# A change to a kernel

A Trainium2 kernel in raw Bass. Each change is traced through the code before it is run; then its result is given, and at the end why.

## The inputs

From the reference program:

~~~python
kernel_name = 'mk_decoder_postln_d4_seqx_r4_945b3a'
~~~

The reference program's inputs, by name, type and shape:

~~~text
x: float32 [16, 128, 256]
ctx_1024: float32 [16, 128, 256]
L0_attn_qkv_w: float32 [256, 768]
L0_attn_qkv_b: float32 [768]
L0_attn_out_w: float32 [256, 256]
L0_attn_out_b: float32 [256]
L0_attn_proj: float32 [16, 16, 64]
L0_xattn_Wq: float32 [256, 256]
L0_xattn_Wk: float32 [256, 256]
L0_xattn_Wv: float32 [256, 256]
L0_ffn_ln1_w: float32 [256]
L0_ffn_ln1_b: float32 [256]
L0_ffn_in_proj_w: float32 [768, 256]
L0_ffn_in_proj_b: float32 [768]
L0_ffn_out_proj_w: float32 [256, 256]
L0_ffn_out_proj_b: float32 [256]
L0_ffn_ln2_w: float32 [256]
L0_ffn_ln2_b: float32 [256]
L0_ffn_router_w: float32 [8, 256]
L0_ffn_w1: float32 [8, 256, 512]
L0_ffn_w2: float32 [8, 512, 256]
L1_attn_norm_w: float32 [256]
L1_attn_Wq: float32 [256, 256]
L1_attn_Wk: float32 [256, 128]
L1_attn_Wv: float32 [256, 128]
L1_attn_Wo: float32 [256, 256]
L1_attn_gate: float32 []
L1_attn_log_temperature: float32 []
L1_xattn_w: float32 [1, 1, 256]
L1_xattn_u: float32 [1, 1, 256]
L1_ffn_wr: float32 [256]
L1_ffn_br: float32 []
L1_ffn_W1: float32 [8, 256, 1024]
L1_ffn_b1: float32 [8, 1024]
L1_ffn_W2: float32 [8, 1024, 256]
L1_ffn_b2: float32 [8, 256]
L2_attn_qkv_w: float32 [256, 768]
L2_attn_c1: float32 []
L2_attn_c2: float32 []
L2_attn_conv1_w: float32 [4, 1, 3]
L2_attn_gn_g: float32 [4]
L2_attn_gn_b: float32 [4]
L2_attn_conv2_w: float32 [1, 4, 3]
L2_attn_conv2_b: float32 [1]
L2_attn_ch_w1: float32 [256, 64]
L2_attn_ch_b1: float32 [64]
L2_attn_ch_w2: float32 [64, 256]
L2_attn_ch_b2: float32 [256]
L2_attn_proj_w: float32 [256, 256]
L2_attn_proj_b: float32 [256]
L2_xattn_Wq: float32 [256, 256]
L2_xattn_bq: float32 [256]
L2_xattn_Wk: float32 [256, 256]
L2_xattn_bk: float32 [256]
L2_xattn_Wv: float32 [256, 256]
L2_xattn_bv: float32 [256]
L2_xattn_Wo: float32 [256, 256]
L2_xattn_bo: float32 [256]
L2_ffn_router_w: float32 [8, 256]
L2_ffn_router_bias: float32 [8]
L2_ffn_sw1: float32 [256, 512]
L2_ffn_sw3: float32 [256, 512]
L2_ffn_sw2: float32 [512, 256]
L2_ffn_ew1: float32 [8, 256, 256]
L2_ffn_ew2: float32 [8, 256, 256]
L3_attn_in_proj_w: float32 [1024, 256]
L3_attn_conv_w: float32 [512, 1, 4]
L3_attn_conv_b: float32 [512]
L3_attn_x_proj_w: float32 [544, 512]
L3_attn_dt_proj_w: float32 [512, 512]
L3_attn_dt_proj_b: float32 [512]
L3_attn_A_log: float32 [512, 16]
L3_attn_D: float32 [512]
L3_attn_out_proj_w: float32 [256, 512]
L3_ffn_k0: bool [512, 1024]
L3_ffn_k1: bool [1024, 1024]
L3_ffn_k2: bool [1024, 256]
L3_ffn_s0: float32 []
L3_ffn_s1: float32 []
L3_ffn_s2: float32 []
~~~

## The kernel

This version passes the check below. Parts that the changes do not touch are left out, as marked.

~~~python
from contextlib import ExitStack
import concourse.bass as bass
from concourse import mybir
F32 = mybir.dt.float32
BF16 = mybir.dt.bfloat16
I32 = mybir.dt.int32
U8 = mybir.dt.uint8
ALU = mybir.AluOpType
ACT = mybir.ActivationFunctionType
AX_X = mybir.AxisListType.X
P = 128
NB = 4
D = 256
# ... lines 14 to 21 left out
EXPERTS = 8
SEQUENCES = 16
GROUPS = 4
ROWS = SEQUENCES * P
# ... lines 26 to 28 left out
SPARE_ROWS = tile_count(2) * TILE
PAIR_DONE = [2, 2, 4, 4]
class Chain:
    def __init__(self, eng, sem):
        self.eng, self.sem, self.n = eng, sem, 0
    def step(self, ins):
        self.n += 1
        ins.then_inc(self.sem, 1)
    def settle(self):
        self.eng.wait_ge(self.sem, self.n)
# ... lines 39 to 41 left out
class Net:
    def __init__(self, nc, cx, params, cols, consts):
        self.nc, self.cx, self.params, self.cols = nc, cx, params, cols
        def sb(name, shape, dt=F32):
            return cx.enter_context(nc.sbuf_tensor(name, shape, dt))
        self.x_all = sb("x_tokens", [P, SEQUENCES, D])
        self.xT_all = sb("x_features", [P, GROUPS, FT, T])
        self.ctx_room = [sb(f"ctx_tokens{i}", [P, NB, D]) for i in range(2)]
        self.r = sb("residual_sum", [P, NB, D])
        self.stats = sb("ln_stats", [P, NB, 6])
        self.mv = sb("ln_mean_var", [P, NB, 2])
        self.var = sb("ln_var_eps", [P, NB])
        self.rvar = sb("ln_inverse_var", [P, NB])
        self.rstd = sb("ln_rstd", [P, NB])
# ... lines 56 to 58 left out
        self.ident = sb("identity", [P, P])
# ... lines 60 to 65 left out
        self.before = sb("earlier_expert", [P, EXPERTS * EXPERTS])
# ... lines 67 to 69 left out
        self.tile_no = sb("tile_numbers", [P, tile_count(2)])
        self.later_block = sb("not_first_block", [P, EXPERTS * SEQUENCES])
# ... lines 72 to 79 stand in the diff
        self.xT = self.xT_all[:, g, :, :]
        self.ctxT = self.ctxT_all[:, g, :, :]
        self.ctx = self.ctx_room[g % 2]
        self.group = g
    def scratch(self, sub):
# ... lines 85 to 91 stand in the diff
        self.nc.all_engine_barrier(sems_to_clear=range(min(nums), max(nums) + 1))
    def weights(self, sub):
        self.stage = sub
        room, at = PLACES[sub]
# ... lines 96 to 104 left out
def transposes(pe, net, src, banks, done, src_ready=None, before=0):
# ... lines 106 to 112 left out
def project(pe, out, w, src, m, start=True, stop=True):
    k = w.shape[1]
    for f in range(k):
        mm = pe.matmul(out, w[:, f, m * P:(m + 1) * P], src[:, f, :], start=start and f == 0,
                       stop=stop and f == k - 1)
# ... lines 118 to 121 left out
        mm = pe.matmul(out, srcT[:, f, seq(b)], w[:, f, :], start=start and f == 0,
                       stop=stop and f == k - 1)
# ... lines 124 to 126 left out
class Finish:
    def __init__(self, net, signals, banks=(0, 1)):
        self.net, self.banks = net, banks
        self.var_ready, self.rstd_ready, self.x_ready, self.xT_in_psum = signals
    def run_dve(self, dve, chain, add, g=0):
        net, nc = self.net, self.net.nc
# ... lines 133 to 147 left out
    def run_act(self, act, g=0):
        net, nc = self.net, self.net.nc
# ... lines 150 to 156 left out
    def run_pe(self, pe, g=0):
        net = self.net
        if net.turn_next:
            if g:
                pe.wait_ge(net.xT_taken, 2 * g)
            transposes(pe, net, net.x, self.banks, self.xT_in_psum, self.x_ready, NB * g)
def load_table(net, func):
    net.table_loads += 1
    at = net.table_loads % 8
# ... lines 166 to 176 left out
    for _ in range(3):
        chain(nc.vector.tensor_tensor(room, out, out, ALU.mult))
        chain(nc.vector.scalar_tensor_tensor(out=room, in0=room, scalar=-0.5, in1=of, op0=ALU.mult, op1=ALU.mult))
        chain(nc.vector.scalar_tensor_tensor(out=out, in0=room, scalar=1.5, in1=out, op0=ALU.add, op1=ALU.mult))
class Norms:
    def __init__(self, net, sb, name, rstd_ready):
        self.net, self.rstd_ready = net, rstd_ready
        self.stats, self.mv = sb(name + "_stats", [P, SEQUENCES, 6]), sb(name + "_mean_var", [P, SEQUENCES, 2])
        self.var, self.rstd, self.room = (sb(name + n, [P, SEQUENCES]) for n in ("_var", "_rstd", "_room"))
    def take(self, chain, n, src):
        chain.step(self.net.nc.vector.bn_stats(self.stats[:, n, :], src))
    def root(self, chain, g):
        nc, of = self.net.nc, slice(NB * g, NB * (g + 1))
# ... lines 190 to 196 left out
    def normalise(self, engine, wait, n, out, src, done):
        wait(self.rstd_ready, n // NB + 1)
        engine.tensor_scalar(out, src, self.mv[:, n, 0:1], self.rstd[:, n:n + 1], ALU.subtract,
                             ALU.mult).then_inc(done, 1)
class Heads16:
    SIDE = (5, 6, 7)
    STEPS = SEQUENCES + 5
    def __init__(self, net, sub, signals, masked, scale, first, pieces, by_act, steps=STEPS):
        self.STEPS = steps
        self.net, self.masked, self.scale, self.first, self.pieces = net, masked, scale, first, pieces
# ... lines 207 to 216 left out
        sb = net.scratch(sub)
# ... lines 218 to 230 left out
    def run_pool(self):
        nc, more = self.net.nc, self.values[1]
        nc.gpsimd.memset(more[:, :, :, DH], 1.0).then_inc(self.ones_ready, 1)
        nc.gpsimd.memset(more[:, :, :, DH + 1:SLOT], 0.0).then_inc(self.ones_ready, 1)
# ... lines 235 to 254 left out
        net, done = self.net, 0
# ... lines 256 to 310 left out
    def run_act(self, act, take, rest=None):
# ... lines 312 to 335 left out
    def run_dve(self, dve, chain, take, rest, between=None):
        net, nc = self.net, self.net.nc
# ... lines 338 to 392 left out
        mm = pe.matmul(out[0:EXPERTS, :], router[:, f, :], xT[:, f, :], start=f == 0, stop=f == FT - 1)
# ... lines 394 to 396 left out
        mm = pe.transpose(out[:, b * EXPERTS:(b + 1) * EXPERTS], rows[0:EXPERTS, seq(b)],
                          net.ident[0:EXPERTS, 0:EXPERTS])
# ... lines 399 to 401 left out
    kind, of = (("x", g - 2), ("c", g - 1), ("y", g - 1), ("", -1))[b]
# ... lines 403 to 407 left out
    def __init__(self, net, sb):
        self.net = net
        self.decay, self.bonus = sb("decay", [P, FT]), sb("bonus", [P, FT])
        self.decays = sb("decays", [P, FT, NB * PAD])
        self.ek, self.ekv = sb("exp_k", [P, NB, PAD]), sb("exp_k_v", [P, NB, PAD])
        self.scans = sb("scans", [P, 4, NB, PAD])
        self.out = sb("quotient", [P, T])
# ... lines 415 to 425 left out
    def run_sp(self, sp, n):
        g, f = divmod(n, FT)
        sp.wait_ge(self.out_ready, n - self.units[0] + 1)
        sp.dma_start(self.net.wkv[g][:, f * T:(f + 1) * T], self.out[:]).then_inc(self.net.wkv_stored, 16)
# ... lines 430 to 461 left out
        data = src[:].rearrange("p b t -> p (b t)")
        mult = self.decays[:, n % FT, :]
# ... lines 464 to 473 left out
        nc, f, at = self.net.nc, n % FT, n - self.units[0]
# ... lines 475 to 502 left out
    def __init__(self, net, banks, signals, order, by_act):
        self.net, self.banks, self.by_act = net, banks, by_act
        self.filled, self.taken_act, self.taken_dve = signals
        self.number = {p: n for n, p in enumerate(order)}
        self.act_upto, self.dve_upto = [], []
        for p in order:
            self.act_upto.append((self.act_upto or [0])[-1] + by_act(p))
            self.dve_upto.append((self.dve_upto or [0])[-1] + (not by_act(p)))
# ... lines 511 to 538 left out
        of = (("x", (k - 8) // 2), ("y", (k - 4) // 2)) if k % 2 == 0 else (("v", k // 2 + 1), ("c", (k - 3) // 2))
# ... lines 540 to 544 left out
        sb = net.scratch(sub)
# ... lines 546 to 786 left out
        added, rstd_ready, x_ready, dve_steps = sig[14:18]
# ... lines 788 to 801 left out
                def store(g):
                    sp.wait_ge(x_ready, NB * (g + 1))
                    net.store_group(sp, g)
# ... lines 805 to 826 left out
                def take(src, kind, g, i):
                    if kind == "k":
                        return nc.scalar.activation(heads.kT[g % 2][:, i, :], src, ACT.Relu,
                                                    bias=w["one_rows"][:, 0:1])
                    return nc.scalar.activation(heads.qT[g % 2][:, i, :], src, ACT.Relu)
# ... lines 832 to 838 left out
                def take(src, kind, g, i):
                    return nc.vector.tensor_scalar(heads.v_heads(g, i),
                                                   src.rearrange("p (b h d) -> p b h d", b=2, h=NH),
                                                   0.0, None, ALU.max)
# ... lines 843 to 874 left out
        h_root, h_ready, xb_ready, x1_ready, base_ready, rstd_ready, x_ready, dve_steps = sig[14:22]
# ... lines 876 to 878 left out
        route = net.routing
# ... lines 880 to 887 left out
        sb = net.scratch(sub)
# ... lines 889 to 892 left out
        before, after = Norms(net, sb, "h", h_root), Norms(net, sb, "x", rstd_ready)
# ... lines 894 to 898 left out
            def _(sp):
                prefetch(sp)
# ... lines 901 to 1075 left out
    shape = [P, n, EXPERTS, EXPERTS]
# ... lines 1077 to 1094 left out
class Routing:
    def __init__(self, net, sb, name, top_k):
        self.net, self.top_k, self.cols = net, top_k, EXPERT_COLS[name]
        self.tiles = tile_count(top_k)
# ... lines 1099 to 1102 left out
        self.slot = [sb(f"slot{k}", [P, SEQUENCES]) for k in range(top_k)]
        self.slot_no = [sb(f"slot_number{k}", [P, SEQUENCES], I32) for k in range(top_k)]
        self.weight = [sb(f"slot_gate{k}", [P, SEQUENCES]) for k in range(top_k)]
# ... lines 1106 to 1116 left out
        self.rounds = {}
# ... lines 1118 to 1131 left out
        mm = pe.matmul(bank[:, 0:n], self.net.ones[:], flat(self.sofar[:, of, :]), start=False, stop=True)
# ... lines 1133 to 1135 left out
    def take_dve(self, bank, of):
        nc, m = self.net.nc, of.stop - of.start
        ins = nc.vector.tensor_tensor(self.rank[:, of, :],
                                      bank[:, 0:m * EXPERTS].rearrange("p (b e) -> p b e", b=m),
                                      self.net.slot0[:].unsqueeze(1).broadcast_to([P, m, EXPERTS]), ALU.add)
        if of.stop == SEQUENCES:
            ins = nc.vector.tensor_copy(self.counts[:], bank[:, m * EXPERTS:(m + 1) * EXPERTS])
        return ins
# ... lines 1144 to 1167 left out
    def table_dve(self, chain):
        net, nc = self.net, self.net.nc
# ... lines 1170 to 1177 left out
        shape = [P, self.tiles, EXPERTS]
# ... lines 1179 to 1192 left out
        net, nc = self.net, self.net.nc
# ... lines 1194 to 1201 left out
class Sparse:
    XT, HIDDEN, OUT = (0, 1), (2, 3, 4, 7), (5, 6)
    def __init__(self, net, sub, name, signals, routing, n_hidden, func, rooms, scale=None, bias=False):
        top_k = routing.top_k
        self.net, self.name, self.top_k, self.n, self.func = net, name, top_k, n_hidden, func
        self.rooms, self.x_rooms, self.scale, self.bias = rooms, min(rooms, 4), scale, bias
        self.tiles = tile_count(top_k)
        (self.xT_in_psum, self.xT_ready, self.hidden_in_psum, self.hidden_ready, self.out_in_psum,
         self.out_ready) = signals[4:10]
        self.stored, self.x_loaded, self.w_loaded = signals[10:12], signals[12:16], signals[16:16 + rooms]
        self.scattered, self.gathered = net.scattered, net.gathered
        self.rows_moved = routing.rows_moved
        self.cols = EXPERT_COLS[name]
        self.slot_no, self.weight, self.table = routing.slot_no, routing.weight, routing.table
        sb = net.scratch(sub)
        self.xt = [sb(f"tile_x{i}", [P, 2, D]) for i in range(self.x_rooms)]
        room = sb("tile_weights", [P, max(rooms * self.cols, top_k * SEQUENCES * D)])
        self.w = [room[:, i * self.cols:(i + 1) * self.cols] for i in range(rooms)]
        self.rows = [tiles(room[:, k * SEQUENCES * D:(k + 1) * SEQUENCES * D], SEQUENCES) for k in range(top_k)]
# ... lines 1221 to 1228 left out
        at = 2 * self.n * D + m
        return self.w[t % self.rooms][:, at:at + 1]
    def b2(self, t):
        at = 2 * self.n * D + self.n
# ... lines 1233 to 1239 stand in the diff
            if t >= self.x_rooms:
# ... lines 1241 to 1245 left out
        def load_w(t):
# ... lines 1247 to 1251 left out
            sp.dma_start(self.w[t % self.rooms],
                         net.params[self.name + "_experts"][:, bass.ds(at, self.cols)]).then_inc(
# ... lines 1254 to 1261 left out
        prefetch(sp)
        for t in range(self.tiles):
            if t + early < self.tiles:
                load_x(t + early)
# ... lines 1266 to 1275 stand in the diff
                    self.rows[k][:, b, :], None, net.slots_dram,
                    bass.IndirectOffsetOnAxis(ap=self.slot_no[k][:, b:b + 1], axis=0)).then_inc(
                        self.gathered[b // NB], 16)
    def run_pe(self, pe):
        net, units = self.net, self.n // 2
# ... lines 1281 to 1319 left out
    def run_act(self, act):
        net, units = self.net, self.n // 2
# ... lines 1322 to 1335 left out
    def run_dve(self, dve):
        net, nc = self.net, self.net.nc
# ... lines 1338 to 1350 left out
        for t in range(self.tiles):
# ... lines 1352 to 1354 left out
            if t >= 2:
                dve.wait_ge(self.stored[t % 2], 16 * (t // 2))
            bank = net.banks[self.OUT[t % 2]].rearrange("p (j d) -> p j d", j=2)
            if self.bias:
                ins = nc.vector.tensor_tensor(self.y[t % 2][:], bank,
# ... lines 1360 to 1363 left out
    def add(self, dve, chain, g, base):
        net, nc = self.net, self.net.nc
        dve.wait_ge(self.gathered[g], 16 * NB * (self.rows_moved + self.top_k))
        def of(b):
            n = g * NB + b
            if self.top_k == 1:
                return nc.vector.tensor_tensor(net.r[:, b, :], base[:, n, :], self.rows[0][:, n, :], ALU.add)
            chain(nc.vector.scalar_tensor_tensor(
                out=net.r[:, b, :], in0=self.rows[0][:, n, :], scalar=self.weight[0][:, n:n + 1],
                in1=base[:, n, :], op0=ALU.mult, op1=ALU.add))
            return nc.vector.scalar_tensor_tensor(
# ... lines 1375 to 1435 stand in the diff
        for kind in members:
            for n in range(kind.start, kind.stop):
                chain.step(nc.vector.bn_aggr(self.mv[:, r, n, :], self.stats[:, r, n, :]))
        chain.settle()
        for kind in members:
# ... lines 1441 to 1444 left out
            else:
                chain(ts(self.var[:, r, kind], var[:, kind], EPS, None, ALU.add))
        of = slice(members[0].start, members[-1].stop)
        inverse_root_dve(self.net, chain, self.rstd[:, r, of], self.var[:, r, of], self.room[:, r, of])
        chain(nc.vector.scalar_tensor_tensor(out=self.shift[:, r, of], in0=mean[:, of], scalar=-1.0,
# ... lines 1450 to 1460 stand in the diff
    wq, wkv, wo = (tiles(w[n], FT) for n in ("wq", "wkv", "wo"))
    with ExitStack() as sub:
        sb = net.scratch(sub)
        temp = sb("temperature", [P, 1])
        squares = sb("squares", [P, NB, 6, HD])
        length, inverse, room = (sb(n, [P, NB, 6]) for n in ("square_sum", "inverse_length", "root_room"))
# ... lines 1467 to 1476 left out
        (hT_in_psum, hT_ready, qkv_in_psum, squares_ready, reduced, v_ready, ones_ready, unit_ready, unitT_in_psum,
         unitT_ready, scores_ready, max_ready, neg_ready, negT_in_psum, negT_ready, shifted_ready, exp_ready,
# ... lines 1479 to 1484 stand in the diff
        route.begin(route_signals)
        keys, octave, fl, above = (sb(n, [P, SEQUENCES]) for n in ("keys", "octave", "floor", "above"))
        whole = sb("whole", [P, SEQUENCES], I32)
        ROUNDS, COUNT = (slice(0, 4), slice(4, 8), slice(8, 16)), 7
        turns = Turns(net, sb, rstd_ready)
# ... lines 1490 to 1492 left out
        def x_of(g):
            return net.x_all[:, NB * g:NB * (g + 1), :]
        with nc.Block() as block:
            @block.sync
            def _(sp):
                prefetch(sp)
                for g in range(GROUPS):
                    sp.wait_ge(qkv_in_psum, NB * (g + 1))
                    sp.wait_ge(net.wkv_stored, 16 * GROUPS * FT)
                    sp.dma_start(net.xT_all[:, g, :, :].rearrange("p f t -> p (f t)"),
                                 net.wkv[g]).then_inc(wkv_loaded[g], 16)
            @block.tensor
# ... lines 1505 to 1511 stand in the diff
                        pe.wait_ge(cT_ready, 2 * (g - 1))
                    for f in range(FT):
                        for b in range(NB):
                            mm = pe.transpose(net.banks[HT[f]][:, seq(b)], x_of(g)[:, b, f * P:(f + 1) * P],
# ... lines 1516 to 1535 left out
                def four(u, lhs_tile, rhs_tile, mask, done, shift):
# ... lines 1537 to 1547 left out
                    for a in range(4):
                        b, i = 2 * u + a // 2, a % 2
                        for j in range(2):
                            rows = slice(HD * j, HD * (j + 1))
# ... lines 1552 to 1634 left out
            def _(act):
# ... lines 1636 to 1674 left out
                def normalise(g, i, kind, done):
                    turns.wait(act, i)
                    for b in range(NB):
                        nc.scalar.activation(x_of(g)[:, b, :], x_of(g)[:, b, :], ACT.Identity,
                                             scale=turns.scale(i, kind, b),
                                             bias=turns.bias(i, kind, b)).then_inc(done, 1)
                def sigmoid(g):
                    act.wait_ge(x1_ready, NB * (g + 1))
# ... lines 1683 to 1693 stand in the diff
                        take_x(g + 1)
                        take_qkv(g + 1)
# ... lines 1696 to 1701 left out
                    if g:
# ... lines 1703 to 1708 stand in the diff
                normalise(GROUPS - 1, GROUPS + 1, turns.LN2, x2_ready)
            @block.vector
# ... lines 1711 to 1718 stand in the diff
                    for b in range(NB):
                        dve.wait_ge(squares_ready, NB * g + b + 1)
                        nc.vector.reduce_sum(length[:, b, :], squares[:, b, :, :], AX_X).then_inc(reduced, 1)
                    dve.wait_ge(reduced, NB * (g + 1))
# ... lines 1723 to 1729 stand in the diff
                    for b in range(NB):
                        dve.wait_ge(v_ready, NB * g + b + 1)
                        tt(qk[:, b, :, :], net.banks[QKV[b]][:, 0:6 * HD].rearrange("p (h d) -> p h d", h=6),
                           inverse[:, b, :].unsqueeze(2).broadcast_to([P, 6, HD]),
                           ALU.mult).then_inc(unit_ready, 1)
                def maxima(g):
                    if g:
                        dve.wait_ge(negT_in_psum, g)
                    for u in range(2):
                        for j in range(2):
                            dve.wait_ge(scores_ready, 4 * g + 2 * u + j + 1)
                            nc.vector.reduce_max(mx[:, 2 * u:2 * u + 2, :, j],
                                                 net.banks[SCORES[u][j]][:].rearrange(
                                                     "p (b i k) -> p b i k", b=2, i=2),
                                                 AX_X).then_inc(max_ready, 1)
# ... lines 1745 to 1783 left out
                def choose(i):
# ... lines 1785 to 1795 left out
                    route.sofar_dve(chain, of)
                def place(i):
                    dve.wait_ge(counted, i + 1)
                    route.take_dve(net.banks[COUNT], ROUNDS[i]).then_inc(counts_taken, 1)
# ... lines 1800 to 1810 stand in the diff
                        second(g - 2)
                    if g:
                        residual(g - 1)
# ... lines 1814 to 1819 stand in the diff
                    if g == GROUPS - 1:
                        dve.wait_ge(net.ready["l1_ffn"], 16)
# ... lines 1822 to 1836 left out
                place(2)
# ... lines 1838 to 1843 stand in the diff
                    pool.wait_ge(x2_ready, of.stop)
                    route.scatter_pool(pool, net.x_all, of)
    net.end_sublayer()
def l1_ffn(net, prefetch):
    nc = net.nc
    with ExitStack() as sub:
        dve_steps = net.signals(40)[39]
        finish = Finish(net, net.signals(40)[32:36])
        experts = Sparse(net, sub, "l1_ffn", net.signals(24), net.routing, 8, ACT.Relu, rooms=3, bias=True)
        with nc.Block() as block:
            @block.sync
            def _(sp):
                experts.run_sp(sp, prefetch)
            @block.tensor
            def _(pe):
                experts.run_pe(pe)
                for g in range(GROUPS):
                    net.use(g)
                    finish.run_pe(pe, g)
            @block.scalar
            def _(act):
                experts.run_act(act)
                for g in range(GROUPS):
                    net.use(g)
                    finish.run_act(act, g)
            @block.vector
            def _(dve):
                chain = Chain(dve, dve_steps)
                experts.run_dve(dve)
                for g in range(GROUPS):
                    net.use(g)
                    finish.run_dve(dve, chain, experts.add(dve, chain, g, net.x_all), g)
            @block.gpsimd
            def _(pool):
                experts.run_pool(pool)
    net.end_sublayer()
CONV = 4
CT_ = CONV * NB
def l2_attn(net, prefetch):
# ... lines 1883 to 1886 left out
    ROWS = slice(0, CT_)
    with ExitStack() as sub:
        sb = net.scratch(sub)
# ... lines 1890 to 1893 left out
        base = sb("attn_base", [P, CONV, NB])
        rows_in = sb("rows", [CT_, P + 2])
# ... lines 1896 to 1911 left out
        finish = Finish(net, net.signals(4))
        QK, V, SMALL, CHANNEL, Y = (2, 3, 4, 5), (6, 7), 0, 1, (2, 3, 4, 5)
        small, channel = net.banks[SMALL], net.banks[CHANNEL]
        with nc.Block() as block:
            @block.sync
            def _(sp):
                prefetch(sp)
# ... lines 1919 to 1978 left out
            def _(dve):
                chain = Chain(dve, dve_steps)
                tt, ts, stt = nc.vector.tensor_tensor, nc.vector.tensor_scalar, nc.vector.scalar_tensor_tensor
# ... lines 1982 to 2058 left out
                def add(b):
                    dve.wait_ge(y_ready, b + 1)
                    return stt(out=net.r[:, b, :], in0=net.banks[Y[b]][:, 0:D], scalar=weights[:, b:b + 1],
                               in1=xb[:, b, :], op0=ALU.mult, op1=ALU.add)
                finish.run_dve(dve, chain, add)
            @block.gpsimd
            def _(pool):
                nc.gpsimd.memset(rows_in[:], 0.0)
                nc.gpsimd.memset(act_in[:], 0.0).then_inc(zeros_ready, 1)
                pool.wait_ge(net.ready["l2_attn"], 16)
                nc.gpsimd.tensor_tensor(xb[:], net.x[:], w["bo"].unsqueeze(1).broadcast_to([P, NB, D]),
                                        ALU.add).then_inc(xb_ready, 1)
# ... lines 2071 to 2077 left out
        xb_ready, rstd_ready, x_ready, dve_steps = sig[14:]
# ... lines 2079 to 2083 left out
        x_all, last = net.x_all, NB * (GROUPS - 1)
        with nc.Block() as block:
            @block.sync
            def _(sp):
                prefetch(sp)
# ... lines 2089 to 2172 left out
        sb = net.scratch(sub)
# ... lines 2174 to 2176 left out
        finish = Finish(net, net.signals(29)[25:])
        route = Routing(net, sb, "l2_ffn", 2)
        route.begin(net.signals(24)[22:])
        experts = Sparse(net, sub, "l2_ffn", net.signals(20), route, 2, ACT.Gelu, rooms=4)
# ... lines 2181 to 2186 left out
        base = tiles(net.xT_all[:].rearrange("p g f t -> p (g f t)"), SEQUENCES)
# ... lines 2188 to 2194 left out
            def _(sp):
                sp.wait_ge(table_ready, 1)
                experts.run_sp(sp, prefetch)
# ... lines 2198 to 2310 left out
            def _(pool):
                route.scatter_pool(pool, net.x_all, every)
                experts.run_pool(pool)
# ... lines 2314 to 2338 left out
        self.net, (self.in_psum, self.steps) = net, signals
        room, at = PLACES["l3_attn"]
# ... lines 2341 to 2347 left out
    def run_pe(self, pe):
        pe.wait_ge(self.net.ready["l3_attn"], 16)
        for i in range(DT_):
            for k in range(DT_):
                mm = pe.matmul(self.net.banks[self.BANKS[i]][:], self.rank[:, k, i * P:(i + 1) * P],
                               self.dt[:, k, :], start=k == 0, stop=k == DT_ - 1)
            mm.then_inc(self.in_psum, 1)
    def run_act(self, act):
        net = self.net
# ... lines 2357 to 2371 left out
        sb = net.scratch(sub)
        u = [sb(f"conv_silu{i}", [P, DT_, T]) for i in range(3)]
        zs = sb("silu_z", [P, DT_, T])
        dt = sb("step", [P, DT_, T])
# ... lines 2376 to 2399 left out
        def x_of(g):
            return net.x_all[:, g * NB:(g + 1) * NB, :]
# ... lines 2402 to 2405 left out
        def normalise(engine, wait, g, b):
            wait(rstd_ready, g + 1)
            engine.tensor_scalar(x_of(g)[:, b, :], net.r[:, b, :], net.mv[:, b, 0:1], net.rstd[:, b:b + 1],
                                 ALU.subtract, ALU.mult).then_inc(x_ready, 1)
# ... lines 2410 to 2714 left out
                def step(g, m):
                    pool.wait_ge(log_ready, g + 1)
                    pool.wait_ge(positive_ready, DT_ * g + m + 1)
                    if g:
                        pool.wait_ge(decay_ready, 2 * ((g - 1) * UNITS + STATES * (m // 2 + 1)))
                    tt(dt[:, m, :], ex[:, m, :], positive[:, m, :], ALU.add).then_inc(dt_ready, 1)
# ... lines 2721 to 2793 left out
    net.stage = "l3_xattn"
    with ExitStack() as sub:
        kv = net.scratch(sub)("kv", [P, NB, FT, D])
        kv_in_psum, kv_ready, y_ready, dve_steps = net.signals(8)[4:]
# ... lines 2798 to 2800 left out
            def _(sp):
                prefetch(sp)
# ... lines 2803 to 2815 left out
            def _(act):
                for b in range(NB):
                    act.wait_ge(kv_in_psum, b + 1)
                    nc.scalar.activation(kv[:, b, :, :].rearrange("p f d -> p (f d)"), net.banks[2 + b][:],
                                         ACT.Copy, scale=1.0 / P).then_inc(kv_ready, 1)
                finish.run_act(act)
            @block.vector
            def _(dve):
                chain = Chain(dve, dve_steps)
                def add(b):
                    dve.wait_ge(y_ready, PAIR_DONE[b])
                    return nc.vector.tensor_tensor(net.r[:, b, :], net.x[:, b, :], half(net, (6, 7), b),
                                                   ALU.add)
                finish.run_dve(dve, chain, add)
# ... lines 2830 to 2832 left out
    def __init__(self, room):
        self.high, self.middle, self.low = room
        self.each = room
def l3_ffn(net, prefetch):
    nc = net.nc
    w = net.weights("l3_ffn")
    with ExitStack() as sub:
# ... lines 2840 to 2863 left out
        with nc.Block() as block:
            @block.sync
            def _(sp):
                prefetch(sp)
                for g in range(GROUPS):
                    sp.wait_ge(finish.x_ready, NB * (g + 1))
                    net.store_out(sp, g)
# ... lines 2871 to 2949 left out
            def _(dve):
# ... lines 2951 to 2976 left out
                def output(g):
                    net.use(g)
                    def add(b):
                        dve.wait_ge(y_ready, NB * g + PAIR_DONE[b])
                        ins = nc.vector.scalar_tensor_tensor(
                            out=net.r[:, b, :], in0=half(net, Y, b), scalar=w["s2"], in1=net.x[:, b, :],
                            op0=ALU.mult, op1=ALU.add)
                        return ins
# ... lines 2985 to 3027 left out
SUBLAYERS = ["l0_attn", "l0_xattn", "l0_ffn_attention", "l0_ffn_experts", "l1_attn", "l1_ffn",
             "l2_attn", "l2_xattn", "l2_ffn", "l3_attn", "l3_xattn", "l3_ffn"]
PLACES = {"l0_attn": (0, 0), "l0_xattn": (1, 0), "l0_ffn_attention": (0, 0), "l0_ffn_experts": (1, 0),
# ... lines 3031 to 3036 left out
def decoder(nc, x, ctx, out, params, cols, consts):
    with ExitStack() as cx:
# ... lines 3039 to 3046 left out
        net.ready = {s: cx.enter_context(nc.semaphore(f"{s}_weights_ready")) for s in SUBLAYERS}
        net.ctx_ready = [cx.enter_context(nc.semaphore(f"ctx{i}_ready")) for i in range(2)]
        net.scattered = cx.enter_context(nc.semaphore("rows_scattered"))
        net.gathered = [cx.enter_context(nc.semaphore(f"rows_gathered{g}")) for g in range(GROUPS)]
# ... lines 3051 to 3054 left out
        net.x_back = [[cx.enter_context(nc.semaphore(f"x_back{i}_group{g}")) for g in range(GROUPS)]
                      for i in range(2)]
        out_stored = cx.enter_context(nc.semaphore("out_stored"))
        between = [nc.dram_tensor(f"stream{i}", x.shape, F32).ap() for i in range(2)]
        net.wkv = nc.dram_tensor("context_quotients", [GROUPS, P, FT * T], F32).ap()
        net.c_rows = nc.dram_tensor("state_outputs", [GROUPS, STATES, T], F32).ap()
        net.slots_dram = nc.dram_tensor("expert_slots", [EXPERTS * ROWS + SPARE_ROWS, D], F32).ap()
        ctx_g = ctx.rearrange("(g b) t d -> g t b d", b=NB)
        x_g = x.rearrange("(g b) t d -> g t b d", b=NB)
        def load_weights(sp, sub):
            n = sum(c for _, c in cols.get(sub, []))
            if n:
                room, at = PLACES[sub]
                sp.dma_start(net.w_room[room][:, at:at + n], params[sub]).then_inc(net.ready[sub], 16)
        def zero_slots(sp, k):
            r = ROWS if k < EXPERTS else SPARE_ROWS
            sp.wait_ge(zeros_ready, 1)
            sp.dma_start(net.slots_dram[k * ROWS:k * ROWS + r, :].rearrange("(j p) d -> p j d", p=P),
                         net.zeros[:].unsqueeze(1).broadcast_to([P, r // P, D])).then_inc(net.slots_zeroed, 16)
# ... lines 3074 to 3077 left out
        def store_group(sp, g):
            sp.dma_start(group_rows(between[0], g), net.x_all[:, g * NB:(g + 1) * NB, :]).then_inc(x_stored[0], 16)
        def load_across(sp):
            sp.wait_ge(x_stored[0], 16 * GROUPS)
            for n in range(SEQUENCES):
                sp.dma_start(net.x_all[:, n, :], across_rows(between[0], n)).then_inc(net.x_back[0][n // NB], 16)
        def store_across(sp, g):
            for n in range(g * NB, (g + 1) * NB):
                sp.dma_start(across_rows(between[1], n), net.x_all[:, n, :]).then_inc(x_stored[1], 16)
        def load_groups(sp):
            sp.wait_ge(x_stored[1], 16 * SEQUENCES)
            for g in range(GROUPS):
                sp.dma_start(net.x_all[:, g * NB:(g + 1) * NB, :], group_rows(between[1], g)).then_inc(
                    net.x_back[1][g], 16)
        def store_out(sp, g):
# ... lines 3093 to 3098 stand in the diff
                def _(sp):
                    for g in range(GROUPS):
                        sp.dma_start(net.x_all[:, g * NB:(g + 1) * NB, :], x_g[g]).then_inc(io_done, 16)
# ... lines 3102 to 3111 left out
                    for g in range(GROUPS):
                        if g >= 2:
                            sp.wait_ge(ctxT_in_psum, 2 * g - 2)
                        sp.dma_start(net.ctx_room[g % 2][:], ctx_g[g]).then_inc(net.ctx_ready[g % 2], 16)
                @block.gpsimd
                def _(pool):
                    nc.gpsimd.memset(net.zeros[:], 0.0).then_inc(zeros_ready, 1)
                    for buf in net.negmax:
                        nc.gpsimd.memset(buf[:], 0.0)
                    nc.gpsimd.memset(net.v1[:], 0.0)
                    nc.gpsimd.drain()
                    nc.gpsimd.memset(net.v1[:, :, :, DH], 1.0)
# ... lines 3124 to 3154 left out
        def run(names):
            for name in names:
                i = SUBLAYERS.index(name)
                net.turn_next = i + 1 < len(SUBLAYERS) and SUBLAYERS[i + 1] in WANTS_XT
                following = SUBLAYERS[i + 1] if i + 1 < len(SUBLAYERS) else None
                def prefetch(sp):
# ... lines 3161 to 3168 stand in the diff
                        for k in range(GROUPS, EXPERTS + 1):
                            zero_slots(sp, k)
                    if name == "l3_xattn" and g + 1 < GROUPS:
                        sp.dma_start(net.ctx_room[(g + 1) % 2][:], ctx_g[g + 1]).then_inc(
                            net.ctx_ready[(g + 1) % 2], 16)
                    elif following == "l3_xattn" and g == 0:
                        sp.dma_start(net.ctx_room[0][:], ctx_g[0]).then_inc(net.ctx_ready[0], 16)
# ... lines 3176 to 3182 left out
        def routing(scope, name, top_k):
            net.routing = Routing(net, lambda n, shape, dt=F32: scope.enter_context(
                nc.sbuf_tensor(f"{name}_route_{n}", shape, dt)), name, top_k)
        with ExitStack() as early:
            room = lambda name, shape, dt=F32: early.enter_context(nc.sbuf_tensor(name, shape, dt))
# ... lines 3188 to 3207 left out
            def _(sp):
                sp.wait_ge(out_stored, 16 * GROUPS)
def rows(a):
    import numpy as np
    k, n = a.shape
    return np.ascontiguousarray(a.reshape(k // P, P, n).transpose(1, 0, 2)).reshape(P, -1)
def spread(v):
# ... lines 3215 to 3341 left out
~~~

## The check

Each version is built for the chip and then run in the instruction-level simulator with its race detector on. The run must end, and the outputs must be finite and agree with the reference within bounds. A version can fail by a data race, a semaphore race, a deadlock, NaN or inf, wrong values, a read of memory that it has not written, or a refusal by the build. The simulator fills memory that was never written with NaN and refuses most reads of bytes that still belong to an earlier tile.

## Change 1, to the kernel above

~~~diff
--- before.py
+++ after.py
@@ -72,8 +72,8 @@
         self.w_room = [sb(f"weights{i}", [P, n]) for i, n in enumerate(cols["room"])]
         self.psum = cx.enter_context(nc.psum_tensor("bank", [P, 8, 512], F32))
         self.banks = [self.psum[:, i, :] for i in range(8)]
-        self.pool = [cx.enter_context(nc.semaphore(f"signal{i}")) for i in range(41)]
-        self.xT_taken = self.pool[40]
+        self.pool = [cx.enter_context(nc.semaphore(f"signal{i}")) for i in range(47)]
+        self.xT_taken = self.pool[46]
         self.consts = consts
     def use(self, g):
         self.x = self.x_all[:, g * NB:(g + 1) * NB, :]
@@ -85,7 +85,7 @@
         return lambda name, shape, dt=F32: sub.enter_context(
             self.nc.sbuf_tensor(f"{self.stage}{self.group}_{name}", shape, dt))
     def signals(self, n):
-        assert n <= 40
+        assert n <= 46
         return self.pool[:n]
     def end_sublayer(self):
         nums = [s.num for s in self.pool]
@@ -1233,7 +1233,7 @@
         return self.w[t % self.rooms][:, at:at + D]
     def tile_rows(self, row):
         return self.net.slots_dram[bass.ds(row, TILE), :].rearrange("(j p) d -> p j d", p=P)
-    def run_sp(self, sp, prefetch):
+    def run_sp(self, sp, prefetch, at_tile={}):
         net = self.net
         row = {}
         def load_x(t):
@@ -1266,10 +1266,14 @@
                 load_w(t + early)
             sp.wait_ge(self.out_ready, t + 1)
             sp.dma_start(self.tile_rows(row[t]), self.y[t % 2][:]).then_inc(self.stored[t % 2], 16)
+            if t in at_tile:
+                at_tile[t](sp)
+    def wait_stored(self, engine):
+        for i in range(2):
+            engine.wait_ge(self.stored[i], 16 * ((self.tiles + 1 - i) // 2))
     def run_pool(self, pool):
         net, nc = self.net, self.net.nc
-        for i in range(2):
-            pool.wait_ge(self.stored[i], 16 * ((self.tiles + 1 - i) // 2))
+        self.wait_stored(pool)
         for b in range(SEQUENCES):
             for k in range(self.top_k):
                 nc.gpsimd.indirect_dma_start(
@@ -1375,61 +1379,117 @@
                 out=net.r[:, b, :], in0=self.rows[1][:, n, :], scalar=self.weight[1][:, n:n + 1],
                 in1=net.r[:, b, :], op0=ALU.mult, op1=ALU.add)
         return of
+class Arrival:
+    def __init__(self, net, slot_no, weight, moved, rows):
+        self.net, self.slot_no, self.weight, self.moved, self.rows = net, slot_no, weight, moved, rows
+    def run_pool(self):
+        net, nc = self.net, self.net.nc
+        for n in range(SEQUENCES):
+            for k, slot_no in enumerate(self.slot_no):
+                nc.gpsimd.indirect_dma_start(
+                    self.rows(k, n), None, net.slots_dram,
+                    bass.IndirectOffsetOnAxis(ap=slot_no[:, n:n + 1], axis=0)).then_inc(net.gathered[n // NB], 16)
+    def sum_dve(self, dve, chain, out, base, n, take):
+        stt = self.net.nc.vector.scalar_tensor_tensor
+        if n % NB == 0:
+            dve.wait_ge(self.net.gathered[n // NB], 16 * NB * (self.moved + len(self.slot_no)))
+        for k, weight in enumerate(self.weight):
+            chain(stt(out=out, in0=self.rows(k, n), scalar=weight[:, n:n + 1], in1=out if k else base, op0=ALU.mult,
+                      op1=ALU.add))
+        take(out)
+PLACES_IN_BLOCK = P // SEQUENCES
+class Homes:
+    def __init__(self, net):
+        self.net = net
+        room = net.ctx_room[1][:].rearrange("p b d -> p (b d)")
+        self.slot_no = [room[:, k * SEQUENCES:(k + 1) * SEQUENCES].bitcast(I32) for k in range(2)]
+        self.weight = [room[:, k * SEQUENCES:(k + 1) * SEQUENCES] for k in range(2, 4)]
+        at = 4 * SEQUENCES
+        self.pick_seq = room[:, at:at + SEQUENCES]
+        self.keep_place = room[:, at + SEQUENCES:at + SEQUENCES + PLACES_IN_BLOCK]
+        self.spread = [room[:, P * (k + 1):P * (k + 2)] for k in range(4)]
+        self.numbers = room[:, 5 * P:5 * P + 2 * SEQUENCES]
+    def spread_dve(self, chain, sources, ready):
+        nc, by_place = self.net.nc, self.net.ident[:].rearrange("q (p s) -> q p s", s=SEQUENCES)
+        chain.step(nc.vector.reduce_sum(self.pick_seq, by_place.rearrange("q p s -> q s p"), AX_X))
+        chain(nc.vector.reduce_sum(self.keep_place, by_place, AX_X))
+        shape = [P, SEQUENCES, PLACES_IN_BLOCK]
+        for k, src in enumerate(sources):
+            nc.vector.tensor_tensor(self.spread[k].rearrange("q (n p) -> q n p", n=SEQUENCES),
+                                    src.unsqueeze(2).broadcast_to(shape),
+                                    self.keep_place.unsqueeze(1).broadcast_to(shape), ALU.mult).then_inc(ready, 1)
+    def bring_pe(self, pe, bank, ready, done):
+        pe.wait_ge(ready, 4)
+        for k in range(4):
+            mm = pe.matmul(bank[:, k * SEQUENCES:(k + 1) * SEQUENCES], self.spread[k], self.pick_seq, start=True,
+                           stop=True)
+        mm.then_inc(done, 1)
+    def take_dve(self, dve, chain, bank, done):
+        nc = self.net.nc
+        dve.wait_ge(done, 1)
+        chain(nc.vector.tensor_scalar(self.numbers, bank[:, 0:2 * SEQUENCES], 0.25, None, ALU.add))
+        for k in range(2):
+            chain.step(nc.vector.tensor_copy(self.slot_no[k], self.numbers[:, k * SEQUENCES:(k + 1) * SEQUENCES]))
+            chain.step(nc.vector.tensor_copy(self.weight[k],
+                                             bank[:, (k + 2) * SEQUENCES:(k + 3) * SEQUENCES]))
+        chain.settle()
 def l0_ffn_experts(net, prefetch):
     nc = net.nc
     w = net.weights("l0_ffn_experts")
     with ExitStack() as sub:
-        dve_steps = net.signals(40)[39]
-        finish = Finish(net, net.signals(40)[32:36])
+        dve_steps, spread_ready, brought = net.signals(40)[37:]
         experts = Sparse(net, sub, "l0_ffn_experts", net.signals(25), net.routing, 4, ACT.Gelu, rooms=4,
                          scale=(w["ln2_w"], w["ln2_b"]))
+        homes, route = Homes(net), net.routing
+        BROUGHT = net.banks[experts.OUT[0]]
+        def store(sp):
+            for g in range(GROUPS):
+                net.store_across(sp, g)
         with nc.Block() as block:
             @block.sync
             def _(sp):
-                experts.run_sp(sp, prefetch)
-                for g in range(GROUPS):
-                    sp.wait_ge(finish.x_ready, NB * (g + 1))
-                    net.store_across(sp, g)
+                experts.run_sp(sp, prefetch, {0: store, 4: net.load_groups})
+                experts.wait_stored(sp)
             @block.tensor
             def _(pe):
+                homes.bring_pe(pe, BROUGHT, spread_ready, brought)
+                pe.wait_ge(dve_steps, 8)
                 experts.run_pe(pe)
-                for g in range(GROUPS):
-                    net.use(g)
-                    finish.run_pe(pe, g)
             @block.scalar
             def _(act):
                 load_table(net, ACT.Gelu)
                 experts.run_act(act)
-                for g in range(GROUPS):
-                    net.use(g)
-                    finish.run_act(act, g)
             @block.vector
             def _(dve):
                 chain = Chain(dve, dve_steps)
+                homes.spread_dve(chain, [a[:] for a in route.slot + route.weight], spread_ready)
+                homes.take_dve(dve, chain, BROUGHT, brought)
+                nc.vector.engine_nop().then_inc(dve_steps, 1)
                 experts.run_dve(dve)
-                for g in range(GROUPS):
-                    net.use(g)
-                    finish.run_dve(dve, chain, experts.add(dve, chain, g, net.x_all), g)
-            @block.gpsimd
-            def _(pool):
-                experts.run_pool(pool)
+    net.homes = homes
     net.end_sublayer()
 Q_HEADS, KV_HEADS, HD = 4, 2, 64
 class Turns:
-    LN2, LN1, RMS = slice(0, 4), slice(4, 8), slice(8, 12)
+    LN2, LN1, RMS, NEW = slice(0, 4), slice(4, 8), slice(8, 12), slice(12, 16)
+    ORDER = [-4, -2, -3, -1] + list(range(GROUPS + 2))
     def __init__(self, net, sb, rstd_ready):
         self.net, self.rstd_ready = net, rstd_ready
-        rounds = GROUPS + 4
-        self.stats = sb("turn_stats", [P, rounds, 3 * NB, 6])
-        self.mv = sb("turn_mean_var", [P, rounds, 3 * NB, 2])
-        self.var, self.rstd, self.room, self.shift = (sb("turn_" + n, [P, rounds, 3 * NB])
+        rounds = len(self.ORDER)
+        self.stats = sb("turn_stats", [P, rounds, 4 * NB, 6])
+        self.mv = sb("turn_mean_var", [P, rounds, 4 * NB, 2])
+        self.var, self.rstd, self.room, self.shift = (sb("turn_" + n, [P, rounds, 4 * NB])
                                                       for n in ("var", "rstd", "room", "shift"))
+    def round_of_new(self, g):
+        return (-4, -3)[g] if g < 2 else g - 3
     def members(self, i):
-        return [kind for kind, g in ((self.LN2, i - 2), (self.LN1, i - 1), (self.RMS, i + 2)) if 0 <= g < GROUPS]
+        if i < -2:
+            return [self.NEW]
+        of = ((self.LN2, i - 2), (self.LN1, i - 1), (self.RMS, i + 2), (self.NEW, i + 3 if i >= -1 else -1))
+        return [kind for kind, g in of if 0 <= g < GROUPS]
     def take(self, chain, i, kind, b, src):
-        chain.step(self.net.nc.vector.bn_stats(self.stats[:, i + 2, kind.start + b, :], src))
+        chain.step(self.net.nc.vector.bn_stats(self.stats[:, self.ORDER.index(i), kind.start + b, :], src))
     def roots(self, chain, i):
-        nc, r, members = self.net.nc, i + 2, self.members(i)
+        nc, r, members = self.net.nc, self.ORDER.index(i), self.members(i)
         tt, ts = nc.vector.tensor_tensor, nc.vector.tensor_scalar
         mean, var = self.mv[:, r, :, 0], self.mv[:, r, :, 1]
         chain.settle()
@@ -1450,11 +1510,11 @@
                                              in1=self.rstd[:, r, of], op0=ALU.mult, op1=ALU.mult))
         nc.vector.engine_nop().then_inc(self.rstd_ready, 1)
     def wait(self, engine, i):
-        engine.wait_ge(self.rstd_ready, i + 3)
+        engine.wait_ge(self.rstd_ready, self.ORDER.index(i) + 1)
     def scale(self, i, kind, b):
-        return self.rstd[:, i + 2, kind.start + b:kind.start + b + 1]
+        return self.rstd[:, self.ORDER.index(i), kind.start + b:kind.start + b + 1]
     def bias(self, i, kind, b):
-        return self.shift[:, i + 2, kind.start + b:kind.start + b + 1]
+        return self.shift[:, self.ORDER.index(i), kind.start + b:kind.start + b + 1]
 def l1_attn(net, prefetch):
     nc = net.nc
     w = net.weights("l1_attn")
@@ -1479,6 +1539,9 @@
          sums_ready, context_ready, cT_in_psum, cT_ready, y_ready, r_ready, rstd_ready, x1_ready, gate_ready,
          wkv_in_psum, gated, added, x2_ready, temp_ready, dve_steps, *wkv_loaded) = net.signals(36)
         counted, counts_taken, *route_signals = net.signals(40)[36:]
+        arrived = net.signals(41)[40]
+        rows = [sb(f"rows{k}", [P, SEQUENCES, D]) for k in range(2)]
+        arrival = Arrival(net, net.homes.slot_no, net.homes.weight, 0, lambda k, n: rows[k][:, n, :])
         choice = net.weights("l1_ffn")
         net.weights("l1_attn")
         route = net.routing
@@ -1505,7 +1568,7 @@
             def _(pe):
                 pe.wait_ge(net.ready["l1_attn"], 16)
                 def turn_x(g):
-                    pe.wait_ge(net.x_back[1][g], 16)
+                    pe.wait_ge(arrived, NB * (g + 1))
                     if g == 1:
                         pe.wait_ge(v_ready, NB)
                     if g >= 2:
@@ -1683,11 +1746,16 @@
                     if g:
                         act.wait_ge(added, g)
                     nc.scalar.activation(gate[:], x_of(g), ACT.Sigmoid).then_inc(gate_ready, 1)
+                def arrive(g):
+                    normalise(g, turns.round_of_new(g), turns.NEW, arrived)
                 act.wait_ge(net.ready["l1_attn"], 16)
                 nc.scalar.activation(temp[:], w["log_temperature"], ACT.Exp).then_inc(temp_ready, 1)
+                arrive(0)
                 take_x(0)
+                arrive(1)
                 take_qkv(0)
                 take_unit(0)
+                arrive(2)
                 act.wait_ge(temp_ready, 1)
                 for g in range(GROUPS):
                     if g + 1 < GROUPS:
@@ -1703,6 +1771,8 @@
                         sigmoid(g - 1)
                     if g >= 2:
                         normalise(g - 2, g, turns.LN2, x2_ready)
+                    if g == 0:
+                        arrive(3)
                 normalise(GROUPS - 1, GROUPS, turns.LN1, x1_ready)
                 sigmoid(GROUPS - 1)
                 normalise(GROUPS - 2, GROUPS, turns.LN2, x2_ready)
@@ -1711,8 +1781,14 @@
             def _(dve):
                 chain = Chain(dve, dve_steps)
                 tt, ts, stt = nc.vector.tensor_tensor, nc.vector.tensor_scalar, nc.vector.scalar_tensor_tensor
+                def arrive(g):
+                    dve.wait_ge(net.x_back[1][g], 16)
+                    for b in range(NB):
+                        x = x_of(g)[:, b, :]
+                        arrival.sum_dve(dve, chain, x, x, NB * g + b, lambda x: turns.take(
+                            chain, turns.round_of_new(g), turns.NEW, b, x))
                 def mean_squares(g):
-                    dve.wait_ge(net.x_back[1][g], 16)
+                    dve.wait_ge(arrived, NB * (g + 1))
                     for b in range(NB):
                         turns.take(chain, g - 2, turns.RMS, b, x_of(g)[:, b, :])
                 def unit_length(g):
@@ -1723,7 +1799,7 @@
                     flat = lambda ap: ap[:].rearrange("p b h -> p (b h)")
                     chain(ts(flat(length), flat(length), 1e-24, None, ALU.max))
                     inverse_root_dve(net, chain, flat(inverse), flat(length), flat(room))
-                    rms = turns.rstd[:, g, turns.RMS]
+                    rms = turns.rstd[:, turns.ORDER.index(g - 2), turns.RMS]
                     chain(tt(inverse[:], inverse[:], rms.unsqueeze(2).broadcast_to([P, NB, 6]), ALU.mult))
                     if g:
                         dve.wait_ge(unitT_in_psum, 3 * g)
@@ -1800,11 +1876,16 @@
                     dve.wait_ge(counts_taken, i + 1)
                     route.slots_dve(chain, ROUNDS[i])
                 route.clear_dve(chain)
-                for g in range(2):
-                    mean_squares(g)
-                    turns.roots(chain, g - 2)
-                    if g == 0:
-                        unit_length(0)
+                arrive(0)
+                turns.roots(chain, -4)
+                mean_squares(0)
+                turns.roots(chain, -2)
+                arrive(1)
+                turns.roots(chain, -3)
+                unit_length(0)
+                arrive(2)
+                mean_squares(1)
+                turns.roots(chain, -1)
                 for g in range(GROUPS):
                     maxima(g)
                     if g >= 2:
@@ -1814,6 +1895,8 @@
                     take_max(g)
                     if g + 1 < GROUPS:
                         unit_length(g + 1)
+                    if g + 3 < GROUPS:
+                        arrive(g + 3)
                     if g + 2 < GROUPS:
                         mean_squares(g + 2)
                     turns.roots(chain, g)
@@ -1838,6 +1921,7 @@
                 route.table_dve(chain)
             @block.gpsimd
             def _(pool):
+                arrival.run_pool()
                 for values in v:
                     nc.gpsimd.memset(values[:, :, :, HD], 1.0).then_inc(ones_ready, 1)
                 for of in ROUNDS:
@@ -3093,6 +3177,7 @@
             sp.dma_start(group_rows(out, g), net.x_all[:, g * NB:(g + 1) * NB, :]).then_inc(out_stored, 16)
         net.zero_slots = zero_slots
         net.store_group, net.store_across, net.store_out = store_group, store_across, store_out
+        net.load_groups = load_groups
         def start():
             with nc.Block() as block:
                 @block.sync
@@ -3161,8 +3246,6 @@
                     g = net.group
                     if name == "l0_ffn_attention":
                         load_across(sp)
-                    if name == "l1_attn":
-                        load_groups(sp)
                     if following and g == 0:
                         load_weights(sp, following)
                     if i == 1:
~~~

### Trace

1. Hunks in order.
 - `self.pool` grows from 41 to 47 semaphores; `xT_taken` moves to index 46; the limit in `signals` becomes 46.
 - `Sparse.run_sp` gains `at_tile`; `wait_stored` is split out of `run_pool`.
 - `Arrival` is new: it gathers from `net.slots_dram` into `rows`, counts on `net.gathered`, and DVE does the weighted sum.
 - `Homes` is new: it lives in `ctx_room[1]`, uses PSUM bank `OUT[0]` = 5, and signals 37, 38, 39.
 - `l0_ffn_experts` loses the gather, the sum and `Finish`. SP stores `x_all` at tile 0 and reloads it at tile 4.
 - `Turns` gains the kind `NEW`, a list `ORDER` of 10 rounds, and 16 columns per round.
 - `l1_attn` gains `arrived` (signal 40), two `rows` buffers [128,16,256], and `arrive` on ACT and DVE. PE and the RMS statistics wait on `arrived` instead of `x_back`.
 - Pool begins `l1_attn` with `arrival.run_pool()`. `load_groups` leaves the prefetch.

2. Signal indices. `net.signals(40)[37:]` gives three names, and `Sparse` holds 0 to 24, so they are disjoint. In `l1_attn`, `signals(36)` is 0 to 35, `[36:]` of 40 is 36 to 39, and `arrived` is 40. `xT_taken` at 46 stays in the range that `end_sublayer` clears. Six more semaphores are far from filling the 256 the Trainium skill gives a core.

3. Does the `Homes` layout overlap itself? The room has 4·256 = 1024 words. `slot_no` takes 0–31, `weight` 32–63, `pick_seq` 64–79, `keep_place` 80–87, `spread` 128–639, `numbers` 640–671. Nothing overlaps. The printed loads into `ctx_room[1]` are the start block (g=1, 3) and `l3_xattn`, neither between the write here and the gathers in `l1_attn`.

4. Arithmetic of the transposition. With q = 16p+s, `keep_place[q,p]` is 1 when q//16 = p and `pick_seq[q,s]` is 1 when q%16 = s. The matmul gives out[8n+p, s] = slot[16p+s, n]. For n=0, p=1, s=3: partition 8, column 3 takes the number at partition 19, block 0. That is right if `across_rows` puts position 8n+p of sequence s on partition 16p+s; that helper is left out, but eight places per block and sixteen sequences fit. Each output has a single nonzero product, and 0.25 guards the conversion to I32 against either truncation or rounding.

5. Order inside `Homes`. `chain.step` then `chain(...)` bring `dve_steps` to 2 (the body of the call is left out; dependent uses elsewhere need it to settle). Four multiplies raise `spread_ready` to 4, which PE awaits. PE writes bank 5 with `start=True` in four disjoint column sets. The Trainium skill says a first matmul clears status bits, not data, so the earlier sets survive. `mm.then_inc(done, 1)` sits on the last matmul, and the skill has matmuls finish in program order.

6. Could PE reuse bank 5 while DVE reads it? In `take_dve` the chain goes to 3, four steps take it to 7, `settle` waits for 7, then `engine_nop` makes 8. `pe.wait_ge(dve_steps, 8)` precedes `experts.run_pe`. `chain` is not used again there, so the extra increment disturbs no count. All increments are DVE's.

7. `x_all` in `l0_ffn_experts`. `store` after tile 0 issues 16 DMAs on `x_stored[1]`; `load_groups` after tile 4 waits 16·16 = 256, so every read of `x_all` and write of `between[1]` has landed before the reload. Could the earlier scatter still be reading at the reload? Tile input can only be loaded after the scatter; the exact wait stands in unprinted lines. The block no longer has `add` or `Finish`, and no printed line uses `x_all` otherwise. The old sum used raw `net.x_all` as base, which is what is reloaded.

8. Stored expert rows. The removed Pool wait is replaced by `experts.wait_stored(sp)`, which waits both halves for every tile before the barrier. The gathers in `l1_attn` therefore follow the stores, and no `stored` increment is pending when the pool is cleared.

9. Gather counts. Per group there are 4·2 gathers of 16 = 128, and `sum_dve` waits 16·4·(0+2) = 128 at n = 0, 4, 8, 12. The totals equal what the old gather left, so later `rows_moved` offsets hold. Can the `l1_attn` scatter overwrite rows still to be gathered? It waits `x2_ready`; group 0's LN2 is ACT's at g=2, behind round 2, which DVE closes after `arrive(3)` waited `gathered[3]`. Closed.

10. Rounds. `ORDER` maps -4, -2, -3, -1, 0…5 to 0…9, and DVE calls `roots` as -4, -2, -3, -1, then 0 onward. `wait(-2)` asks for 2, `wait(-3)` for 3, `wait(-1)` for 4. Members: -4 and -3 only NEW; -2 RMS of group 0; -1 RMS 1 and NEW 2; 0 RMS 2 and NEW 3; 1 LN1 0 and RMS 3; 2 LN2 0 and LN1 1. Every `of` slice is contiguous and every member has had its `take` first. NEW takes the printed `else` branch adding `EPS`, provided the hidden branch tests RMS.

11. Deadlock, first trips. DVE: arrive 0, round -4, `mean_squares(0)` waits `arrived` 4. ACT's first `arrive(0)` needs only `rstd_ready` 1. PE `turn_x(0)` needs 4. DVE then does round -2, arrive 1, round -3, and `unit_length(0)` waits for ACT's `take_qkv(0)`, which follows ACT's `arrive(1)` needing 3. Available. ACT `arrive(2)` needs 4; DVE gets there through `mean_squares(1)`, needing `arrived` 8. Available.

12. Middle and last trips. At g=0 ACT ends with `arrive(3)` waiting for round 0. DVE before it runs `maxima(0)`, `take_max(0)`, `unit_length(1)`, `arrive(3)`, `mean_squares(2)` (`arrived` 12, done). `unit_length(1)` needs `take_qkv(1)`, which ACT runs early at g=0. At g=1 `mean_squares(3)` needs 16, given at the end of ACT's g=0. No cycle appears; the bodies of `take_max` and the PE loop are not printed.

13. Visibility in place. DVE writes `x`, settles, takes statistics; `roots` settles before `rstd_ready`; ACT overwrites `x` after it; PE and DVE read after `arrived`. DVE waited `x_back[1][g]` first, so the others inherit that order.

14. Names and prefetch. `rows = slice(...)` in `four` is local to that function, so the lambda keeps the buffers. `l1_attn` needs `net.group` 0 for its prefetch; formerly group 3 was left behind, so a reset must already exist outside the printed lines.

15. Space. `rows` adds 2·16·256·4 = 32768 bytes per partition and `Turns` (384+128+256)·4 = 3072. The total for `l1_attn` cannot be formed.

16. Weighing. No printed line shows a fault. The riskiest new access is the early reload of `x_all`, closed by `sp.wait_ge(x_stored[1], 16 * SEQUENCES)` and DVE's `x_back` wait. The remaining risks are the unprinted space total and layout helper. A pass is expected.

Verdict before the run: it passes the check (chance of passing: 77 in 100).

### Result

The version passed the check.

## Why change 1 passed

A near version read memory that it had not written, or went out of bounds:

~~~text
RuntimeError: Attempt to read data for sbuf tensor l1_attn0_turn_rstd (id: 184) accessed memory that's potentially conflicting with
  - l0_ffn_attention0_chosen (line 85, 
~~~

From that version to this one:

~~~diff
--- before.py
+++ after.py
@@ -1800,5 +1800,5 @@
                     chain(ts(flat(length), flat(length), 1e-24, None, ALU.max))
                     inverse_root_dve(net, chain, flat(inverse), flat(length), flat(room))
-                    rms = turns.rstd[:, g, turns.RMS]
+                    rms = turns.rstd[:, turns.ORDER.index(g - 2), turns.RMS]
                     chain(tt(inverse[:], inverse[:], rms.unsqueeze(2).broadcast_to([P, NB, 6]), ALU.mult))
                     if g:
~~~

The change most easily breaks where a round number and a row of `turn_rstd` part. Before, round i stood in row i + 2, so `turns.rstd[:, g, turns.RMS]` found round g - 2. Now `ORDER` is `[-4, -2, -3, -1]` and then 0 to 5, so the RMS rounds -2, -1, 0 and 1 of groups 0 to 3 stand in rows 1, 3, 4 and 5. `take`, `roots`, `scale`, `bias` and `wait` moved to `ORDER.index(i)`; `unit_length` reads the tile directly, so its own line had to move too.

The near version kept `g`. For group 0 that is row 0, round -4, whose only member is `NEW`: `roots` writes columns 12 to 15, and the read takes 8 to 11. Nothing has written them. The message names `l1_attn0_turn_rstd` and the earlier `l0_ffn_attention0_chosen`; the first read, of group 0, is the likely one. Group 1 would have read group 0's factors from row 1, and group 2 the unwritten columns of row 2 (not run).

With `turns.ORDER.index(g - 2)` group 0 reads row 1, which `turns.roots(chain, -2)` fills before `unit_length(0)`. The deciding rule is the check's refusal of a read of bytes that still belong to an earlier tile, together with the code's row map.

On a chip. No chip run of this version is shown, and a pass in the simulator leaves that open.

The trace in hindsight. The forecast was right, but no step tests the line that the near version isolates. Step 10 comes nearest: it has the rows, the members and the waits, yet never sets `rms = turns.rstd[...]` against them, and step 1 leaves that edit out. Step 16 instead names "the early reload of `x_all`" as the riskiest access.

Step 4 is false in "partition 8, column 3 takes the number at partition 19": with n=0 and p=1, 8n+p is 1, so partition 1 takes it.

The layout in step 4, the `EPS` branch in step 10, the reset in step 14 and the space in step 15 rested on left-out lines; the pass settles them for the simulator.

To carry over. When a change replaces an arithmetic row index by a lookup in a reordered list, check every direct subscript of that tile, also outside the class, and confirm for the first trip that the row and columns read are ones already written.
